# A change to a kernel

A Trainium2 kernel in Tile. Each change is traced through the code before it is run; then its result is given, and at the end why.

## The inputs

From the reference program:

~~~python
kernel_name = 'mk_conv_preact_d2_conv_nchw128_1a9ae1'
~~~

The reference program's inputs, by name, type and shape:

~~~text
x: float32 [16, 128, 64, 64]
L0_conv_g_pos: float32 [3, 128, 128, 3, 3]
L0_conv_g_neg: float32 [3, 128, 128, 3, 3]
L0_conv_bias: float32 [128]
L0_conv_input_factor: float32 []
L0_conv_output_factor: float32 []
L1_conv_Wq: float32 [64, 128]
L1_conv_Wk: float32 [64, 128]
L1_conv_Wv: float32 [64, 128]
L1_conv_B: float32 [64, 64]
L1_conv_Wm: float32 [128, 64]
~~~

## The kernel

This version passes the check below.

~~~python
from contextlib import ExitStack
import numpy as np
import concourse.bass as bass
import concourse.tile as tile
from concourse import mybir
from concourse._compat import with_exitstack
FP = mybir.dt.float32
I32 = mybir.dt.int32
I16 = mybir.dt.int16
I8 = mybir.dt.int8
AF = mybir.ActivationFunctionType
ALU = mybir.AluOpType
AX = mybir.AxisListType
LEVELS = 127.0
VOLT = 0.6 / 127.0
LIN = float(np.float32(0.01)) * 256.0 * VOLT
CUB = LIN * 0.1 * VOLT * VOLT
QMAX = 16.0 * 256.0
EPS = 1e-5
LAST = """
    xn0 xn1 kp0 qp0 vp0 ek0 qp1 ekv0 xn2 den0 num0 kp1 g0 u0 vp1 ek1 o10 ln0 den1 ekv1 ex0 xn3 kp2
    o20 g1 o30 num1 op0 ek2 u1 vp2 xa0 o11 ln1 xb0 ex1 den2 ekv2 o21 num2 qp2 g2 o31 kp3 op1 u2 ek3
    o12 ln2 vp3 xa1 ex2 xb1 den3 ekv3 o22 num3 qp3 g3 o32 u3 op2 ln3 o13 xa2 ex3 xb2 o23 o33 op3
    xa3 xb3
"""
RECIP = float(0x7EF311C7)
RSQRT = float(0x5F3759DF)
@with_exitstack
def conv_preact_kernel(
    ctx: ExitStack,
    tc: tile.TileContext,
    x: bass.AP,
    g_pos: bass.AP,
    g_neg: bass.AP,
    bias: bass.AP,
    in_f: bass.AP,
    out_f: bass.AP,
    wq_t: bass.AP,
    wk_t: bass.AP,
    wv_t: bass.AP,
    b_t: bass.AP,
    wm_t: bass.AP,
    out: bass.AP,
):
    nc = tc.nc
    B, C, H, W = x.shape
    IC = wq_t.shape[1]
    P = 128
    HW = H * W
    N = 512
    CH = 1024
    NCH = HW // CH
    NX = 2
    GS = C // 32
    T = H // 4
    W2 = W // 2
    RW = 2 * (W2 + 1)
    const = ctx.enter_context(tc.tile_pool(name="const", bufs=1))
    xpool = ctx.enter_context(tc.tile_pool(name="xp", bufs=NX))
    x2pool = ctx.enter_context(tc.tile_pool(name="x2", bufs=4))
    small = ctx.enter_context(tc.tile_pool(name="small", bufs=2))
    one = ctx.enter_context(tc.tile_pool(name="one", bufs=1))
    work = ctx.enter_context(tc.tile_pool(name="work", bufs=2))
    spool = ctx.enter_context(tc.tile_pool(name="sp", bufs=2))
    dpool = ctx.enter_context(tc.tile_pool(name="dp", bufs=4))
    ps = ctx.enter_context(tc.tile_pool(name="ps", bufs=1, space=bass.MemoryType.PSUM))
    ps_z = ctx.enter_context(tc.tile_pool(name="ps_z", bufs=2, space=bass.MemoryType.PSUM))
    nc.scalar.preload_act_table_set("natural_log_exp_and_others")
    def load(pool, b, q, nm, eng):
        t = pool.tile([P, CH], FP, tag="x", name=f"{nm}_{b}_{q}")
        eng.dma_start(t, x[b].rearrange("c h w -> c (h w)")[:, bass.ts(q, CH)])
        return t
    v = const.tile([P, 2, T, RW], FP, name="v")
    cd = const.tile([P, 4, T, 2 * W2], FP, name="cd")
    cs = const.tile([P, 4, T * W2], FP, name="cs")
    cq = const.tile([P, 4, T * W2], FP, name="cq")
    gmat = const.tile([P, T, 4, RW], FP, name="gmat")
    emat = const.tile([P, T, 2, RW], FP, name="emat")
    f = const.tile([P, 38, RW], FP, name="f")
    xfirst = [load(xpool, 0, 0, "xi", nc.sync), load(xpool, 0, 1, "xi", nc.scalar)]
    scratch = gmat.rearrange("p a b c -> p (a b c)")
    for q, eng in ((2, nc.sync), (3, nc.scalar)):
        t = scratch[:, (q - 2) * CH : (q - 1) * CH]
        eng.dma_start(t, x[0].rearrange("c h w -> c (h w)")[:, bass.ts(q, CH)])
        xfirst.append(t)
    inf = const.tile([P, 1], FP, name="inf")
    nc.gpsimd.dma_start(inf, in_f.partition_broadcast(P))
    ofs = const.tile([P, 1], FP, name="ofs")
    nc.gpsimd.dma_start(ofs, out_f.partition_broadcast(P))
    bias_sb = const.tile([P, 1], FP, name="bias_sb")
    nc.gpsimd.dma_start(bias_sb, bias)
    grp = const.tile([P, C // GS, GS], FP, name="grp")
    nc.gpsimd.memset(grp, 1.0 / GS)
    nc.gpsimd.affine_select(
        out=grp, in_=grp, compare_op=ALU.is_ge, fill=0.0, base=0,
        pattern=[[-GS, C // GS], [0, GS]], channel_multiplier=1,
    )
    nc.gpsimd.affine_select(
        out=grp, in_=grp, compare_op=ALU.is_ge, fill=0.0, base=GS - 1,
        pattern=[[GS, C // GS], [0, GS]], channel_multiplier=-1,
    )
    grp2 = grp.rearrange("p a b -> p (a b)")
    magic = const.tile([P, 1], FP, name="magic")
    nc.gpsimd.memset(magic, RECIP)
    ns = []
    for k in range(2):
        n = const.tile([P, 16, RW], I16, name=f"n_{k}")
        nc.gpsimd.memset(n, 0.0)
        ns.append(n)
    us, ud = [], []
    loaded = []
    def load_weights(i, g, gn):
        nc.sync.dma_start(g, g_pos[:, i].rearrange("c y x o -> c (y x) o"))
        (nc.scalar if i == 0 else nc.sync).dma_start(gn, g_neg[:, i].rearrange("c y x o -> c (y x) o"))
        loaded.append((g, gn))
    def weights(i):
        for _ in weight_steps(i):
            pass
    def weight_steps(i):
        g, gn = loaded[i]
        (nc.gpsimd if i == 0 else nc.vector).tensor_tensor(g, g, gn, ALU.subtract)
        u = const.tile([P, 4, 4, C], FP, name=f"us_{i}")
        w = const.tile([P, 2, 3, C], FP, name=f"ud_{i}")
        g0, g1, g2 = (g.rearrange("p (y x) o -> p x y o", x=3)[:, k] for k in range(3))
        r = gn.rearrange("p (x y) o -> p x y o", x=3)
        nc.scalar.activation(r[:, 1], g1, AF.Copy, scale=-1.0 / 6.0)
        yield
        nc.vector.tensor_tensor(r[:, 0], g0, g2, ALU.add)
        nc.vector.scalar_tensor_tensor(u[:, 0, 0:3], r[:, 0], -1.0 / 6.0, r[:, 1], ALU.mult, ALU.add)
        nc.vector.scalar_tensor_tensor(u[:, 1, 0:3], r[:, 0], -1.0 / 6.0, r[:, 1], ALU.mult, ALU.subtract)
        yield
        nc.vector.scalar_tensor_tensor(r[:, 2], g2, 4.0, g0, ALU.mult, ALU.add)
        nc.scalar.activation(r[:, 0], g1, AF.Copy, scale=1.0 / 12.0)
        nc.vector.scalar_tensor_tensor(u[:, 2, 0:3], r[:, 2], 1.0 / 24.0, r[:, 0], ALU.mult, ALU.add)
        nc.vector.scalar_tensor_tensor(u[:, 3, 0:3], r[:, 2], 1.0 / 24.0, r[:, 0], ALU.mult, ALU.subtract)
        nc.scalar.activation(w[:, 0], g0, AF.Copy, scale=0.25)
        nc.scalar.activation(w[:, 1], g2, AF.Copy)
        yield
        flat = lambda a: a.rearrange("p a o -> p (a o)")
        e = flat(g)[:, 0 : 4 * C].rearrange("p (a o) -> p a o", o=C)
        h = flat(g)[:, 4 * C : 8 * C].rearrange("p (a o) -> p a o", o=C)
        nc.vector.tensor_tensor(e, u[:, :, 0], u[:, :, 2], ALU.add)
        nc.scalar.activation(h, u[:, :, 1], AF.Copy, scale=0.5)
        nc.scalar.activation(u[:, :, 3], u[:, :, 2], AF.Copy, scale=-1.0)
        nc.vector.scalar_tensor_tensor(u[:, :, 1], e, 0.5, h, ALU.mult, ALU.add)
        nc.vector.scalar_tensor_tensor(u[:, :, 2], e, 0.5, h, ALU.mult, ALU.subtract)
        us.append(u)
        ud.append(w)
        yield
    def layer1_weights():
        w3 = const.tile([P, 3, IC], FP, name="w3")
        for k, src in enumerate((wq_t, wk_t, wv_t)):
            nc.scalar.dma_start(w3[:, k], src)
        wm = const.tile([P, C], FP, name="wm")
        braw = const.tile([P, IC], FP, name="braw")
        for h in range(2):
            nc.scalar.dma_start(wm[h * IC : (h + 1) * IC, :], wm_t)
            nc.scalar.dma_start(braw[h * IC : (h + 1) * IC, :], b_t)
        eb = const.tile([P, P], FP, name="eb")
        nc.gpsimd.memset(eb, 0.0)
        for h in range(2):
            r = slice(h * IC, (h + 1) * IC)
            nc.scalar.activation(eb[r, r], braw[r, :], AF.Exp)
        return w3[:, 0], w3[:, 1], w3[:, 2], wm, eb
    def group_norm(mean, ms, nm, factor=None, add=None, fill=lambda: None):
        sm = lambda k: small.tile([P, 1], FP, tag=k, name=k + nm)
        if add is not None:
            mb = sm("mb")
            nc.vector.tensor_tensor(mb, mean, add, ALU.add)
            mean = mb
        pm = ps_z.tile([P, N], FP, tag="z", name=f"pm{nm}")
        nc.tensor.matmul(pm[:, 0:1], grp2, mean, start=True, stop=True)
        fill()
        m = sm("m")
        nc.vector.tensor_copy(m, pm[:, 0:1])
        d = sm("d")
        nc.vector.tensor_tensor(d, mean, m, ALU.subtract)
        sq = sm("sq")
        nc.vector.scalar_tensor_tensor(sq, d, d, ms, ALU.mult, ALU.add)
        pv = ps_z.tile([P, N], FP, tag="z", name=f"pv{nm}")
        nc.tensor.matmul(pv[:, 0:1], grp2, sq, start=True, stop=True)
        fill()
        var = sm("v")
        nc.vector.tensor_scalar(var, pv[:, 0:1], EPS, None, ALU.add)
        y = sm("y")
        nc.vector.tensor_scalar(y.bitcast(I32), var.bitcast(I32), -0.5, RSQRT, ALU.mult, ALU.add)
        t = sm("t")
        s = sm("s")
        for k in range(3):
            nc.vector.scalar_tensor_tensor(t, y, y, var, ALU.mult, ALU.mult)
            nc.vector.tensor_scalar(t, t, -0.5, 1.5, ALU.mult, ALU.add)
            if k < 2:
                nc.vector.tensor_tensor(y, y, t, ALU.mult)
            elif factor is None:
                nc.vector.tensor_tensor(s, y, t, ALU.mult)
            else:
                nc.vector.scalar_tensor_tensor(s, y, t, factor, ALU.mult, ALU.mult)
        nb = sm("nb")
        if add is None:
            nc.vector.scalar_tensor_tensor(nb, m, -1.0, s, ALU.mult, ALU.mult)
        else:
            nc.vector.scalar_tensor_tensor(nb, add, m, s, ALU.subtract, ALU.mult)
        return s, nb
    class Input:
        def __init__(self, b):
            self.b = b
            self.st = small.tile([P, 2 * NCH, 6], FP, tag="stx", name=f"stx_{b}")
        def chunk(self, q, nm):
            return xfirst[q] if self.b == 0 else load(xpool, self.b, q, nm, nc.sync)
        def stats(self, q):
            t = self.chunk(q, "xi")
            for k in range(2):
                nc.vector.bn_stats(self.st[:, 2 * q + k, :], t[:, bass.ts(k, N)])
        def norm(self, fill=lambda: None):
            self.mv = small.tile([P, 2], FP, tag="mvx", name=f"mvx_{self.b}", bufs=3)
            nc.vector.bn_aggr(self.mv, self.st.rearrange("p a b -> p (a b)"))
            self.s, self.nb = group_norm(self.mv[:, 0:1], self.mv[:, 1:2], f"x_{self.b}", inf, fill=fill)
        def quantize(self, q, n, vector=False):
            t = self.chunk(q, "xj")
            if vector:
                for c in range(2):
                    nc.vector.tensor_scalar(
                        n[:, :, c * (W2 + 1) : c * (W2 + 1) + W2],
                        t.rearrange("p (r w c) -> p c r w", r=16, c=2)[:, c],
                        self.s, self.nb, ALU.mult, ALU.add,
                    )
            else:
                nc.scalar.activation(
                    n.rearrange("p r (c w) -> p r c w", c=2)[:, :, :, 0:W2],
                    t.rearrange("p (r w c) -> p r c w", r=16, c=2),
                    AF.Identity, bias=self.nb, scale=self.s,
                )
        def clip(self, q, n):
            n = n.rearrange("p r w -> p (r w)")
            nc.vector.tensor_scalar(n, n, LEVELS, -LEVELS, ALU.min, ALU.max)
        def square(self, q, n):
            if q == 0:
                nc.vector.memset(f[:, 0], 0.0)
            if q == 2:
                nc.scalar.activation(f[:, 0:5], f[:, 28:33], AF.Copy)
            if q == 3:
                nc.vector.memset(f[:, 37], 0.0)
            nc.scalar.activation(
                self.rows(q), n.rearrange("p r w -> p (r w)"), AF.Square, scale=float(np.sqrt(CUB))
            )
        def rows(self, q):
            r0 = (1, 17, 5, 21)[q]
            return f[:, r0 : r0 + 16].rearrange("p r w -> p (r w)")
        def value(self, q, n):
            fq = self.rows(q)
            nc.vector.scalar_tensor_tensor(fq, fq, LIN, n.rearrange("p r w -> p (r w)"), ALU.add, ALU.mult)
        def dac(self, q):
            n = ns[q % 2]
            self.quantize(q, n)
            self.clip(q, n)
            self.square(q, n)
            self.value(q, n)
        def span(self, k):
            t0, t1 = ((0, 7), (7, 16))[k]
            n = 4 * (t1 - t0)
            return slice(t0, t1), f[:, 2 : 2 + n], f[:, 0:n]
        def g_rows(self, k):
            t, hi, lo = self.span(k)
            nc.vector.tensor_tensor(
                gmat[:, t].rearrange("p t r w -> p (t r w)"),
                hi.rearrange("p r w -> p (r w)"), lo.rearrange("p r w -> p (r w)"), ALU.subtract,
            )
        def e_rows(self, k):
            t, hi, lo = self.span(k)
            tiles = lambda a: a.rearrange("p (t r) w -> p t r w", r=4)[:, :, 1:3]
            nc.vector.scalar_tensor_tensor(emat[:, t], tiles(lo), -4.0, tiles(hi), ALU.mult, ALU.add)
        def differences(self, k):
            self.g_rows(k)
            self.e_rows(k)
        def point(self, i, o):
            g, e = gmat, emat
            a, k, c = {
                0: (g[:, :, 0], -4.0, g[:, :, 2]),
                1: (e[:, :, 0], 1.0, e[:, :, 1]),
                2: (e[:, :, 0], -1.0, e[:, :, 1]),
                3: (g[:, :, 1], 2.0, g[:, :, 2]),
                4: (g[:, :, 1], -2.0, g[:, :, 2]),
                5: (g[:, :, 1], -4.0, g[:, :, 3]),
            }[i]
            nc.vector.scalar_tensor_tensor(o, a, k, c, ALU.mult, ALU.add)
        def pair(self, i):
            z = f[:, 0 : 2 * T]
            self.point(i + 1, z[:, T : 2 * T])
            self.point(i, z[:, 0:T])
            return self.columns(slice(i - 1, i + 1), z)
        def columns(self, k, z):
            ev, od = z[:, :, 0:W2], z[:, :, W2 + 1 : 2 * W2 + 1]
            flat = lambda a: a[:, k].rearrange("p i (t w) -> p (i t) w", w=W2)
            nc.vector.tensor_tensor(flat(cs), od, ev, ALU.add)
            nc.vector.tensor_tensor(flat(cq), od, ev, ALU.subtract)
            return nc.vector.tensor_tensor(
                cd[:, k].rearrange("p i t w -> p (i t) w"),
                z[:, :, 0 : 2 * W2], z[:, :, 1 : 2 * W2 + 1], ALU.subtract,
            )
    D = (W2, 0, W2 + 1, 1)
    def mm(o, w, r, start, stop):
        nc.tensor.matmul(
            o if len(r.shape) == 2 else o.rearrange("p (t w) -> p t w", w=W2), w, r,
            start=start, stop=stop, skip_group_check=True,
        )
    px = ps.tile([P, 4, N], FP, name="px")
    py = ps.tile([P, 2, N], FP, name="py")
    class Block:
        def __init__(self, b, i):
            self.b, self.i = b, i
            self.nm = f"{b}_{i}"
            self.sum, self.dif, self.ys = [None, None], [None, None], [None, None]
        def product(self, c, k, w, src, start=False, stop=False):
            i = self.pts[k]
            mm(px[:, 2 * c + k], us[self.i][:, i - 1, w], src(i - 1), start, stop)
        def first(self, h):
            self.pts = ((2, 1), (4, 3))[h]
            for k in range(2):
                self.product(0, k, 1, lambda i: cs[:, i], True, True)
            self.m1 = dpool.tile([P, 2, N], FP, tag="d", name=f"m1_{self.nm}_{h}")
            nc.scalar.activation(self.m1, px[:, 0:2], AF.Copy)
        def second(self):
            for k in range(2):
                self.product(0, k, 2, lambda i: cq[:, i], False, True)
            nc.scalar.activation(px[:, 2:4], px[:, 0:2], AF.Copy, scale=-1.0)
        def others(self, h):
            for k in range(2):
                self.product(0, k, 0, lambda i: cd[:, i, :, W2 : 2 * W2], False, True)
            for k in range(2):
                self.product(1, k, 3, lambda i: cd[:, i, :, 0:W2], False, True)
            s = spool.tile([P, 2, 2, N], FP, tag="s", name=f"s_{self.nm}_{h}")
            nc.scalar.activation(s[:, :, 0], px[:, 0:2], AF.Copy)
            nc.vector.scalar_tensor_tensor(s[:, :, 1], self.m1, 2.0, px[:, 2:4], ALU.mult, ALU.add)
            d = self.m1
            nc.vector.tensor_tensor(d, s[:, 1], s[:, 0], ALU.subtract)
            nc.vector.tensor_tensor(s[:, 1], s[:, 1], s[:, 0], ALU.add)
            self.sum[h], self.dif[h] = s[:, 1], d
        def rows(self, part):
            if self.i == 0:
                return self.acc[:, :, 1:3] if part == 0 else self.acc[:, :, 0:4:3]
            t = one.tile([P, T, 2, W], I16, tag=f"y{part}", name=f"y{part}_{self.nm}")
            return t
        def row(self, y, k):
            return y[:, :, k].rearrange("p t (w c) -> p c t w", c=2)
        def start_acc(self, acc):
            if self.i == 0:
                acc = one.tile([P, T, 4, W], I16, tag="acc", name=f"acc_{self.b}")
            self.acc = acc
            return acc
        def bounds(self, y, part):
            nc.vector.tensor_scalar(y, y, QMAX, -QMAX, ALU.min, ALU.max)
            if self.i == 0:
                nc.vector.tensor_scalar(y, y, 2.0, None, ALU.mult)
            else:
                a = self.acc[:, :, 1:3] if part == 0 else self.acc[:, :, 0:4:3]
                nc.vector.tensor_tensor(a, a, y, ALU.add)
        def row_bounds(self, h):
            y, a = self.yo[:, :, h], self.acc[:, :, 3 * h]
            nc.vector.tensor_scalar(y, y, QMAX, -QMAX, ALU.min, ALU.max)
            nc.vector.tensor_tensor(a, a, y, ALU.add)
        def t3(self, a):
            return a.rearrange("p c (t w) -> p c t w", w=W2)
        def seeds(self, h, y):
            self.ys[h] = y
            if h == 0:
                nc.vector.tensor_tensor(y, self.sum[0], self.sum[1], ALU.add)
            else:
                nc.vector.scalar_tensor_tensor(y, self.dif[1], 8.0, self.dif[0], ALU.mult, ALU.add)
        def middle(self):
            y = self.rows(0)
            for k, (a, z) in enumerate(((2.0, self.dif), (4.0, self.sum))):
                o, z0, z1 = self.row(y, k), self.t3(z[0]), self.t3(z[1])
                for c in range(2):
                    nc.vector.scalar_tensor_tensor(o[:, c], z1[:, c], a, z0[:, c], ALU.mult, ALU.add)
            self.bounds(y, 0)
        def outer(self, h, c):
            for t in range(3):
                d = D[t + c]
                mm(self.ys[h][:, c], ud[self.i][:, h, t], v[:, h, :, d : d + W2], False, t == 2)
        def take(self, h):
            if h == 0:
                self.yo = self.rows(1)
            nc.scalar.activation(self.row(self.yo, h), self.t3(self.ys[h]), AF.Copy)
    class End:
        def __init__(self, b, acc, mean):
            self.b, self.acc, self.mean = b, acc, mean
            self.m = 2 * NCH if b == B - 1 else NCH
            self.sums = small.tile([P, 2, self.m], FP, tag="sums", name=f"sums_{b}")
            self.nc = self.sm("negc")
            self.x2 = []
        def sm(self, k, n=1):
            return small.tile([P, n], FP, tag=k, name=f"{k}_{self.b}")
        def square(self, q, a, k):
            junk = work.tile([P, CH], I8, tag="junk", name=f"junk_{self.b}_{k}")
            if len(a.shape) == 2:
                o = junk
            else:
                n = a.shape[1] * a.shape[2] * a.shape[3]
                o = junk[:, 0:n].rearrange("p (t r w) -> p t r w", t=a.shape[1], r=a.shape[2])
            nc.scalar.activation(o, a, AF.Square, bias=self.nc, accum_out=self.sums[:, 1, k : k + 1])
        def chunk(self, q):
            t = x2pool.tile([P, CH], FP, tag="x", name=f"x2_{self.b}_{q}")
            self.x2.append(t)
            a = self.acc[:, 4 * q : 4 * q + 4].rearrange("p t r w -> p (t r w)")
            nc.scalar.activation(t, a, AF.Copy, scale=ofs, accum_out=self.sums[:, 0, q : q + 1])
            nc.gpsimd.dma_start(
                t, x[self.b].rearrange("c h w -> c (h w)")[:, bass.ts(q, CH)], accum_op=ALU.add
            )
            if q == 0:
                nc.vector.scalar_tensor_tensor(
                    self.nc, self.sums[:, 0, 0:1], -1.0 / CH, self.mean, ALU.mult, ALU.subtract
                )
        def load(self):
            self.x2 = [load(x2pool, self.b, q, "xr", nc.sync) for q in range(NCH)]
        def part(self, q, r, k):
            a = self.acc[:, 4 * q : 4 * q + 4, r]
            t = self.x2[q].rearrange("p (t r w) -> p t r w", t=4, r=4)[:, :, r]
            nc.vector.scalar_tensor_tensor(
                t, a, ofs, t, ALU.mult, ALU.add, accum_out=self.sums[:, 0, k : k + 1]
            )
            if k == 0:
                nc.vector.tensor_scalar(self.nc, self.sums[:, 0, 0:1], -1.0 / (CH * 3 // 4), None, ALU.mult)
            self.square(q, t, k)
        def norm(self):
            tot = self.sm("tot", 2)
            nc.vector.tensor_reduce(tot, self.sums, AX.X, ALU.add)
            nc.vector.tensor_scalar(tot, tot, 1.0 / HW, None, ALU.mult)
            if self.b < B - 1:
                nc.vector.tensor_tensor(tot[:, 0:1], tot[:, 0:1], self.mean, ALU.add)
            d = self.sm("dc")
            nc.vector.tensor_tensor(d, tot[:, 0:1], self.nc, ALU.add)
            neg = self.sm("neg")
            nc.vector.scalar_tensor_tensor(neg, d, d, tot[:, 1:2], ALU.mult, ALU.subtract)
            ms = self.sm("ms")
            nc.vector.tensor_scalar(ms, neg, -1.0, None, ALU.mult)
            return group_norm(tot[:, 0:1], ms, f"y_{self.b}", add=bias_sb)
    class Pair:
        def __init__(self, b, p, x2, s, nb):
            self.b, self.p, self.x2, self.s, self.nb = b, p, x2[p], s, nb
        def ps(self, nm):
            return ps_z.tile([P, N], FP, tag="z", name=f"{nm}_{self.b}_{self.p}")
        def sb(self, nm):
            return one.tile([P, N], FP, tag=nm, name=f"{nm}_{self.b}_{self.p}")
        def two(self):
            t = one.tile([P, 2, N], FP, tag="gu", name=f"gu_{self.b}_{self.p}")
            return t[:, 0], t[:, 1]
        def project(self, w, nm):
            t = self.ps(nm)
            for h in range(2):
                nc.tensor.matmul(
                    t[h * IC : (h + 1) * IC, :], w, self.xn[:, bass.ts(h, N)], start=True, stop=True
                )
            return t
        def norm(self):
            self.xn = one.tile([P, CH], FP, tag="xn", name=f"xn_{self.b}_{self.p}")
            nc.scalar.activation(self.xn, self.x2, AF.Identity, bias=self.nb, scale=self.s)
        def keys(self):
            kp = self.project(wk, "kp")
            vq = self.project(wv, "vp")
            self.ek = self.sb("ek")
            nc.scalar.activation(self.ek, kp, AF.Exp)
            self.ekv = self.sb("ekv")
            nc.vector.tensor_tensor(self.ekv, self.ek, vq, ALU.mult)
        def sums(self):
            den = self.ps("den")
            nc.tensor.matmul(den, eb, self.ek, start=True, stop=True)
            num = self.ps("num")
            nc.tensor.matmul(num, eb, self.ekv, start=True, stop=True)
            g, u = self.two()
            nc.scalar.activation(g.bitcast(I32), den.bitcast(I32), AF.Identity, bias=magic, scale=-1.0)
            nc.vector.tensor_tensor(u, g, den, ALU.mult)
            nc.scalar.activation(u, u, AF.Ln)
            nc.scalar.activation(u, u, AF.Exp, scale=-1.0)
            self.o = self.sb("o")
            nc.vector.tensor_tensor(self.o, g, num, ALU.mult)
            nc.vector.tensor_tensor(self.o, self.o, u, ALU.mult)
        def query(self, nxt):
            qp = self.project(wq, "qp")
            nc.vector.tensor_tensor(self.o, self.o, qp, ALU.mult)
            if nxt is not None:
                nxt.norm()
        def result(self):
            b, p = self.b, self.p
            t = one.tile([P, CH], FP, tag="gu", name=f"r_{b}_{p}")
            for h in range(2):
                op = self.ps(f"op{h}")
                r = slice(h * IC, (h + 1) * IC)
                nc.tensor.matmul(op, wm[r, :], self.o[r, :], start=True, stop=True)
                nc.scalar.activation(t[:, bass.ts(h, N)], op, AF.Identity, bias=bias_sb)
            nc.gpsimd.dma_start(self.x2, t, accum_op=ALU.add)
            nc.sync.dma_start(out[b].rearrange("c h w -> c (h w)")[:, bass.ts(p, CH)], self.x2)
    class LastPair(Pair):
        def __init__(self, b, p, x2, s, nb, z):
            super().__init__(b, p, x2, s, nb)
            self.z, self.q = z, py[:, p % 2]
            t = spool.tile([P, 4, N], FP, tag="s", name=f"t_{b}_{p}")
            self.eks, self.ekvs, self.gs, self.us = (t[:, k] for k in range(4))
            self.os = dpool.tile([P, 2, N], FP, tag="d", name=f"o_{b}_{p}")[:, 0]
            self.x = cd[:, p].rearrange("p t w -> p (t w)")
        def two_halves(self, o, w):
            for h in range(2):
                nc.tensor.matmul(o[h * IC : (h + 1) * IC, :], w, self.x[:, bass.ts(h, N)], start=True, stop=True)
        def xn(self):
            nc.scalar.activation(self.x, self.x2, AF.Identity, bias=self.nb, scale=self.s)
        def kp(self):
            self.two_halves(px[:, 0], wk)
        def vp(self):
            self.two_halves(px[:, 1], wv)
        def qp(self):
            self.two_halves(self.q, wq)
        def ek(self):
            nc.scalar.activation(self.eks, px[:, 0], AF.Exp)
        def ekv(self):
            nc.vector.tensor_tensor(self.ekvs, self.eks, px[:, 1], ALU.mult)
        def den(self):
            nc.tensor.matmul(self.z[0], eb, self.eks, start=True, stop=True)
        def num(self):
            nc.tensor.matmul(self.z[1], eb, self.ekvs, start=True, stop=True)
        def g(self):
            nc.scalar.activation(
                self.gs.bitcast(I32), self.z[0].bitcast(I32), AF.Identity, bias=magic, scale=-1.0
            )
        def u(self):
            nc.vector.tensor_tensor(self.us, self.gs, self.z[0], ALU.mult)
        def ln(self):
            nc.scalar.activation(self.us, self.us, AF.Ln)
        def ex(self):
            nc.scalar.activation(self.us, self.us, AF.Exp, scale=-1.0)
        def o1(self):
            nc.vector.tensor_tensor(self.os, self.gs, self.z[1], ALU.mult)
        def o2(self):
            nc.vector.tensor_tensor(self.os, self.os, self.us, ALU.mult)
        def o3(self):
            nc.vector.tensor_tensor(self.os, self.os, self.q, ALU.mult)
        def op(self):
            for h in range(2):
                r = slice(h * IC, (h + 1) * IC)
                nc.tensor.matmul(px[:, 2 + h], wm[r, :], self.os[r, :], start=True, stop=True)
        def add(self, h):
            p = self.p
            xj = self.x2[:, bass.ts(h, N)]
            nc.vector.scalar_tensor_tensor(xj, px[:, 2 + h], bias_sb, xj, ALU.add, ALU.add)
            nc.sync.dma_start(
                out[self.b].rearrange("c h w -> c (h w)")[:, p * CH + h * N : p * CH + (h + 1) * N], xj
            )
        def xa(self):
            self.add(0)
        def xb(self):
            self.add(1)
    def layer1_last(b, x2, s, nb):
        z = [ps_z.tile([P, N], FP, tag="z", name=f"z_{k}_last") for k in range(2)]
        pairs = {}
        with tc.manual_schedule(
            engines={mybir.EngineType.PE, mybir.EngineType.DVE, mybir.EngineType.Activation}
        ):
            for e in LAST.split():
                k, p = e[:-1], int(e[-1])
                if p not in pairs:
                    pairs[p] = LastPair(b, p, x2, s, nb, z)
                getattr(pairs[p], k)()
    def layer1_steps(b, x2, s, nb):
        pairs = [Pair(b, p, x2, s, nb) for p in range(NCH)]
        pairs[0].norm()
        for p, pair in enumerate(pairs):
            yield pair.keys
            yield pair.sums
            yield lambda: pair.query(pairs[p + 1] if p + 1 < NCH else None)
            yield pair.result
    wtile = lambda p, nm: p.tile([P, 9, C], FP, tag="s" if p is spool else "x", name=nm)
    load_weights(0, wtile(spool, "g_0"), wtile(spool, "gn_0"))
    wq, wk, wv, wm, eb = layer1_weights()
    for i in (1, 2):
        load_weights(i, wtile(x2pool, f"g_{i}"), wtile(x2pool, f"gn_{i}"))
    zero = dpool.tile([P, 2, N], FP, tag="d", name="zero")
    nc.gpsimd.memset(zero, 0.0)
    for o in (px[:, 2], px[:, 3], py[:, 0], py[:, 1]):
        nc.tensor.matmul(o, grp2, zero[:, 0], start=True, stop=True)
    cur = Input(0)
    nq = ns + [one.tile([P, 16, RW], I16, tag=f"y{k}", name=f"n_{2 + k}") for k in range(2)]
    for n in nq[2:]:
        nc.gpsimd.memset(n, 0.0)
    with tc.manual_schedule(engines={mybir.EngineType.DVE, mybir.EngineType.Activation}):
        w = weight_steps(0)
        for q in range(NCH):
            cur.stats(q)
        next(w)
        nc.vector.tensor_scalar(inf, inf, LEVELS, None, ALU.mult)
        cur.norm(lambda: next(w))
        cur.quantize(0, nq[0])
        cur.quantize(1, nq[1], vector=True)
        cur.clip(1, nq[1])
        cur.clip(0, nq[0])
        cur.square(1, nq[1])
        cur.square(0, nq[0])
        cur.quantize(2, nq[2])
        cur.quantize(3, nq[3])
        cur.value(1, nq[1])
        cur.value(0, nq[0])
        cur.clip(2, nq[2])
        cur.differences(0)
        cur.clip(3, nq[3])
        cur.square(2, nq[2])
        cur.square(3, nq[3])
        next(w)
        cur.value(2, nq[2])
        cur.value(3, nq[3])
        cur.e_rows(1)
        z = [spool.tile([P, T, RW], FP, tag="s", name=f"z_{k}") for k in range(2)]
        for k in (1, 0):
            cur.point(1 + k, z[k])
            cur.columns(slice(k, k + 1), z[k])
        cur.g_rows(1)
        last = cur.pair(3)
        nc.vector.tensor_scalar(ofs, ofs, 1.0 / 128.0, None, ALU.mult)
    cur.point(0, v[:, 0])
    cur.point(5, v[:, 1])
    steps = iter(())
    def step():
        f_ = next(steps, None)
        if f_ is not None:
            f_()
    prev = None
    accs, means = {}, {}
    nxt = None
    end = None
    for c in range(B + 1):
        if c == B:
            end = End(c - 1, accs[c - 1], None)
            end.load()
        for i in range(3):
            for h in range(2):
                k = 2 * i + h
                blk = None
                if c < B:
                    if h == 0:
                        cblk = Block(c, i)
                        accs[c] = cblk.start_acc(accs.get(c))
                    blk = cblk
                    blk.first(h)
                if prev is not None:
                    if c < B or h == 0:
                        prev.seeds(h, py)
                    if c == B and h == 0:
                        prev.seeds(1, px[:, 2:4])
                    if h == 0:
                        prev.middle()
                step()
                if prev is not None:
                    prev.outer(h, 0)
                if blk is not None:
                    blk.second()
                if prev is not None:
                    prev.outer(h, 1)
                    prev.take(h)
                    if h == 1 and c < B:
                        prev.bounds(prev.yo, 1)
                step()
                if c == B - 1 and k > 1:
                    step()
                if blk is not None:
                    blk.others(h)
                step()
                if c == 0 and k < 2:
                    with tc.issue_after(last.ins):
                        weights(k + 1)
                if 0 < c < B and k < 2:
                    cur.point(5 * k, v[:, k])
                if c + 1 < B:
                    if k == 0:
                        nxt = Input(c + 1)
                        with tc.issue_after(last.ins):
                            nxt.stats(0)
                            nxt.stats(1)
                    elif k == 1:
                        with tc.issue_after(last.ins):
                            nxt.stats(2)
                            nxt.stats(3)
                        nxt.norm()
                        means[c + 1] = nxt.mv[:, 0:1]
                    elif k == 2:
                        nxt.dac(0)
                        nxt.dac(1)
                    elif k == 3:
                        nxt.differences(0)
                        nxt.dac(2)
                        nxt.dac(3)
                    elif k == 4:
                        nxt.differences(1)
                        nxt.pair(1)
                    else:
                        nxt.pair(3)
                        cur = nxt
                if c == 0 and k == 0:
                    means[0] = cur.mv[:, 0:1]
                if c == B and k < 2:
                    prev.row_bounds(k)
                    for q in range(NCH):
                        end.part(q, slice(0, 3) if k == 0 else slice(3, 4), q + NCH * k)
                    if k == 1:
                        layer1_last(c - 1, end.x2, *end.norm())
                elif k == 1 and c > 0:
                    end = End(c - 1, accs.pop(c - 1), means.pop(c - 1))
                    for q in range(NCH):
                        end.chunk(q)
                    for q in range(NCH):
                        end.square(q, end.x2[q], q)
                    steps = layer1_steps(c - 1, end.x2, *end.norm())
                if h == 1:
                    prev = blk
                if c == B and k == 1:
                    break
def kernel(**inputs):
    import concourse.bacc as _bacc
    from concourse.bass_utils import run_bass_kernel_spmd as _run
    a = {n: np.asarray(v) for n, v in inputs.items()}
    laid = {
        "x": a["x"],
        "g_pos": a["L0_conv_g_pos"].transpose(2, 0, 3, 4, 1),
        "g_neg": a["L0_conv_g_neg"].transpose(2, 0, 3, 4, 1),
        "bias": a["L0_conv_bias"].reshape(-1, 1),
        "in_f": a["L0_conv_input_factor"].reshape(1, 1),
        "out_f": a["L0_conv_output_factor"].reshape(1, 1),
        "wq_t": a["L1_conv_Wq"].T,
        "wk_t": a["L1_conv_Wk"].T,
        "wv_t": a["L1_conv_Wv"].T,
        "b_t": a["L1_conv_B"].T,
        "wm_t": a["L1_conv_Wm"].T,
    }
    nc = _bacc.Bacc("TRN2", target_bir_lowering=False, num_devices=1)
    arrays, args = {}, []
    for name, v in laid.items():
        v = np.ascontiguousarray(v)
        arrays[f"in_{name}_dram"] = v
        args.append(
            nc.dram_tensor(f"in_{name}_dram", v.shape, mybir.dt.from_np(v.dtype), kind="ExternalInput").ap()
        )
    args.append(nc.dram_tensor("out_0_dram", laid["x"].shape, FP, kind="ExternalOutput").ap())
    with tile.TileContext(nc) as tc:
        conv_preact_kernel(tc, *args)
    r = _run(nc, [arrays], core_ids=[0])
    return r.results[0]["out_0_dram"]
~~~

## The check

Each version is built for the chip and then run in the instruction-level simulator with its race detector on. The run must end, and the outputs must be finite and agree with the reference within bounds. A version can fail by a data race, a semaphore race, a deadlock, NaN or inf, wrong values, a read of memory that it has not written, or a refusal by the build. The simulator fills memory that was never written with NaN and refuses most reads of bytes that still belong to an earlier tile. Tile gives a tile its slot at its first write; tiles of one tag take their slots in the order in which the code first writes them, while other ready work may be reordered; a deadlock over slots is found when the kernel is built.

## Change 1, to the kernel above

~~~diff
--- before.py
+++ after.py
@@ -18,10 +18,10 @@
 QMAX = 16.0 * 256.0
 EPS = 1e-5
 LAST = """
-    xn0 xn1 kp0 qp0 vp0 ek0 qp1 ekv0 xn2 den0 num0 kp1 g0 u0 vp1 ek1 o10 ln0 den1 ekv1 ex0 xn3 kp2
-    o20 g1 o30 num1 op0 ek2 u1 vp2 xa0 o11 ln1 xb0 ex1 den2 ekv2 o21 num2 qp2 g2 o31 kp3 op1 u2 ek3
-    o12 ln2 vp3 xa1 ex2 xb1 den3 ekv3 o22 num3 qp3 g3 o32 u3 op2 ln3 o13 xa2 ex3 xb2 o23 o33 op3
-    xa3 xb3
+    xn0 kp0 xn2 vp0 ek0 den0 xn1 qp0 g0 kp1 ek1 ekv0 u0 vp1 xn3 den1 g1 num0 kp2 ln0 ekv1 ex0 o10
+    ek2 u1 o20 ln1 ex1 num1 den2 kp3 o11 vp2 g2 o30 u2 o21 ekv2 ln2 ek3 op0 xb0 den3 qp1 g3 xa0 ex2
+    num2 u3 o31 ln3 o12 vp3 op1 qp2 o22 ekv3 xa1 num3 ex3 xb1 o32 o13 o23 qp3 op2 o33 xa2 xb2 op3 xa3
+    xb3
 """
 RECIP = float(0x7EF311C7)
 RSQRT = float(0x5F3759DF)
@@ -287,12 +287,16 @@
             z = f[:, 0 : 2 * T]
             self.point(i + 1, z[:, T : 2 * T])
             self.point(i, z[:, 0:T])
-            return self.columns(slice(i - 1, i + 1), z)
-        def columns(self, k, z):
+            self.column_sums(slice(i - 1, i + 1), z)
+            return self.column_differences(slice(i - 1, i + 1), z)
+        def flat(self, a, k):
+            return a[:, k].rearrange("p i (t w) -> p (i t) w", w=W2)
+        def column_sums(self, k, z):
             ev, od = z[:, :, 0:W2], z[:, :, W2 + 1 : 2 * W2 + 1]
-            flat = lambda a: a[:, k].rearrange("p i (t w) -> p (i t) w", w=W2)
-            nc.vector.tensor_tensor(flat(cs), od, ev, ALU.add)
-            nc.vector.tensor_tensor(flat(cq), od, ev, ALU.subtract)
+            nc.vector.tensor_tensor(self.flat(cs, k), od, ev, ALU.add)
+        def column_differences(self, k, z):
+            ev, od = z[:, :, 0:W2], z[:, :, W2 + 1 : 2 * W2 + 1]
+            nc.vector.tensor_tensor(self.flat(cq, k), od, ev, ALU.subtract)
             return nc.vector.tensor_tensor(
                 cd[:, k].rearrange("p i t w -> p (i t) w"),
                 z[:, :, 0 : 2 * W2], z[:, :, 1 : 2 * W2 + 1], ALU.subtract,
@@ -493,7 +497,8 @@
         def __init__(self, b, p, x2, s, nb, z):
             super().__init__(b, p, x2, s, nb)
             self.z, self.q = z, py[:, p % 2]
-            t = spool.tile([P, 4, N], FP, tag="s", name=f"t_{b}_{p}")
+            t = (scratch[:, 0 : 4 * N], scratch[:, 4 * N : 8 * N], emat.rearrange("p a b c -> p (a b c)"))[p % 3]
+            t = t[:, 0 : 4 * N].rearrange("p (k n) -> p k n", n=N)
             self.eks, self.ekvs, self.gs, self.us = (t[:, k] for k in range(4))
             self.os = dpool.tile([P, 2, N], FP, tag="d", name=f"o_{b}_{p}")[:, 0]
             self.x = cd[:, p].rearrange("p t w -> p (t w)")
@@ -608,7 +613,9 @@
         z = [spool.tile([P, T, RW], FP, tag="s", name=f"z_{k}") for k in range(2)]
         for k in (1, 0):
             cur.point(1 + k, z[k])
-            cur.columns(slice(k, k + 1), z[k])
+            cur.column_sums(slice(k, k + 1), z[k])
+        for k in (1, 0):
+            cur.column_differences(slice(k, k + 1), z[k])
         cur.g_rows(1)
         last = cur.pair(3)
         nc.vector.tensor_scalar(ofs, ofs, 1.0 / 128.0, None, ALU.mult)
~~~

### Trace

1. The diff, hunk by hunk.
 - `LAST`: a new order for the steps of the four `LastPair` objects. It touches px banks 0 to 3, py banks 0 and 1, both "z" tiles, and `cd[:, p]`.
 - `pair`/`columns`: `columns` is split into `column_sums` (writes `cs`) and `column_differences` (writes `cq` and `cd`), with a helper `flat(a, k)`.
 - `LastPair.__init__`: the four work rows leave pool tag "s" and become views of `gmat` (two halves) and `emat`, picked by `p % 3`.
 - Start-up: both `column_sums` are issued first, then both `column_differences`, so z[0] and z[1] are live together.

2. Completeness of `LAST`. Each pair needs xn kp vp qp ek ekv den num g u ln ex o1 o2 o3 op xa xb, which is 18 names. Pair 0 reads xn kp vp ek den qp g ekv u num ln ex o1 o2 o3 op xb xa, which is 18. Pairs 1, 2 and 3 also count to 18, for 72 in all. `e[:-1]` turns "o10" into `o1` of pair 0, and "xb3" into `xb` of pair 3. No name is missing or doubled.

3. Is any value consumed before it is produced inside one pair?
 - Pair 0: `ekv0` follows `vp0` and `ek0`; `num0` follows `ekv0`; `u0` follows `g0`; `ln0`, `ex0`, `o10`, `o20`, `o30`, `op0` follow in that order, with `qp0` long before `o30`.
 - Pair 1: `ex1` and `o11` precede `o21`; `qp1` precedes `o31`; `op1` follows.
 - Pair 2: `ekv2` precedes `num2`, `ex2` and `o12` precede `o22`, and `qp2` precedes `o32`.
 - Pair 3: `num3 ex3 ... o13 o23 qp3 op2 o33 ... op3 xa3 xb3`.
 Every producer is ahead.

4. Does a shared PSUM bank get overwritten between pairs? The overwriting step must come after the last reader in the printed order.
 - px 0: `ek0` before `kp1`, `ek1` before `kp2`, `ek2` before `kp3`.
 - px 1: `ekv0 u0 vp1`; `ekv1` before `vp2`; `ekv2` before `vp3`.
 - z[0]: `u0` before `den1`, `u1` before `den2`, `u2` before `den3`.
 - z[1]: `o10` before `num1`, `o11` before `num2`, `o12` before `num3`.
 - py 0: `o30` before `qp2`. py 1: `o31` before `qp3`.
 - px 2 and 3: `xb0` and `xa0` before `op1`; `xa1` and `xb1` before `op2`; `xa2 xb2 op3`.
 Tile therefore sees the intended read-then-write pairs and can order them across engines. The value hazard is absent in all ten resources.

5. Bank collisions: the Trainium skill's PSUM page says two engines on one bank and quadrant collide, and different row tiles must not write one bank together. `op` uses rows 0:64 into px 2 and rows 64:128 into px 3, which are different banks. `two_halves` uses K=128 with column tiles on disjoint partitions. Engine pairs on one bank are all tracked dependences, since these are Tile tiles and no wait is hand-written.

6. New work rows: do they fit? `C = 128`, `H = W = 64` (`x` is [16, 128, 64, 64]; `T*W2` must equal N=512, which matches T=16, W2=32) give RW = 66. `gmat` holds 16*4*66 = 4224 floats, and 8N = 4096 fits. `emat` holds 16*2*66 = 2112, and 4N = 2048 fits. The slice `t[:, 0 : 4 * N]` then splits as k=4, n=512. `bitcast(I32)` keeps the 4-byte size. ScalarE and VectorE write SBUF and TensorE reads it, all legal, and every offset is a multiple of 4 bytes.

7. Pairs 0 and 3 share `scratch[:, 0:2048]`. Can pair 3 destroy live rows of pair 0?
 - `ek3` overwrites the row last read by `den0` and `ekv0`, both far earlier.
 - `ekv3` overwrites the row last read by `num0`, earlier.
 - `g3` overwrites the row last read by `o10`, earlier.
 - `u3` overwrites the row last read by `o20`, earlier.
 Pair 1 owns 2048:4096 and pair 2 owns `emat`, with no overlap.

8. Is anyone still using `gmat` or `emat` for the convolution? Readers are `point` calls. For batch B-1 these come at `c = B-2` (k 4 and 5, the `pair` calls) and at `c = B-1` through `cur.point(5 * k, v[:, k])` with k 0 and 1. At `c == B` the guard `0 < c < B` is false and no `Input` is built. `outer` reads `v` and `ud`. The first `ek0` is traced after all of these, and both buffers are single const tiles, so the write-after-read is tracked through the view. Closed.

9. Pool "d": pairs are created in order 0, 2, 1, 3, while first writes come as `o10 o11 o12 o13`. Slots go at first write and there are 4 for 4 tiles. Earlier holders (`m1`, the `dif` views) end with `seeds` and `middle`, traced before. No slot wait points forward.

10. `xn2` now precedes `xn1`. `self.x` is `cd[:, p]`, a separate 1024-float plane for each p; the last conv readers of `cd` are `others` at `c = B-1`. `xa`/`xb` write `x2[p]` only after every `xn`, since `xn3` precedes `op0`.

11. Start-up: can z[0] and z[1] both hold a slot? Tag "s" has 2 slots, held earlier by `g_0` and `gn_0`. The `next(w)` calls number one, two through `cur.norm(lambda: next(w))` (two `fill()` calls), and one after `square(3)`: four, the last yield. All reads of g and gn are thus traced before `point(2, z[1])`. z_1 takes one slot and z_0 the other; neither needs the other's release. The next "s" tile comes in `others`, after the differences.

12. Split functions: `column_differences` recomputes `ev` and `od`, calls `self.flat(cq, k)` with both arguments, and returns the `cd` instruction, so `last.ins` holds. No caller of `columns` remains. z[1] is not altered by `point(1, z[0])`. In `pair`, sums and differences read the same f rows before anything rewrites them. `cs`, `cq` and `cd` receive the same values as before.

13. Weighing: no fault was met in order, slots, size or names. The riskiest new access is pair 3 rewriting pair 0's rows in `scratch[:, 0 : 4 * N]`; the string closes it by placing `o20` ahead of `ek3`, `g3` and `u3`. The forecast is that the check passes.

Verdict before the run: it passes the check (chance of passing: 92 in 100).

### Result

The version passed the check. It also gave the right result on a Trainium2 chip.

## Why change 1 passed

A near version deadlocked:

~~~text
DeadlockException: Deadlock detected!
Tile t_15_2_7636 (needed by I-7654, InstActivation from kernel.py::516) is waiting for a slot of tag 's' of pool 'sp' (bufs=2); all of that tag's slots are held by t_15_0_7623, t_15_1_7626.
If the tiles on a line above must be live at the same time, raise bufs= for their tag or give some of them another tag.
  line 744, in kernel: with tile.TileContext(nc) as tc:
~~~

From that version to this one:

~~~diff
--- before.py
+++ after.py
@@ -19,8 +19,8 @@
 EPS = 1e-5
 LAST = """
-    xn0 xn1 kp0 ek0 vp0 kp1 xn2 den0 ekv0 num0 ek1 vp1 g0 u0 den1 kp2 qp0 g1 ln0 ek2 ekv1 o10 u1
-    num1 vp2 o11 ex0 ln1 den2 ekv2 ex1 g2 o20 o21 o30 qp1 num2 xn3 u2 op0 o31 ln2 xb0 vp3 op1 o12
-    ex2 xa0 kp3 qp2 ek3 den3 xb1 o22 ekv3 num3 o32 op2 xa1 g3 u3 o13 ln3 xb2 ex3 o23 qp3 o33 op3 xa2
-    xb3 xa3
+    xn0 kp0 xn2 vp0 ek0 den0 xn1 qp0 g0 kp1 ek1 ekv0 u0 vp1 xn3 den1 g1 num0 kp2 ln0 ekv1 ex0 o10
+    ek2 u1 o20 ln1 ex1 num1 den2 kp3 o11 vp2 g2 o30 u2 o21 ekv2 ln2 ek3 op0 xb0 den3 qp1 g3 xa0 ex2
+    num2 u3 o31 ln3 o12 vp3 op1 qp2 o22 ekv3 xa1 num3 ex3 xb1 o32 o13 o23 qp3 op2 o33 xa2 xb2 op3 xa3
+    xb3
 """
 RECIP = float(0x7EF311C7)
@@ -498,5 +498,6 @@
             super().__init__(b, p, x2, s, nb)
             self.z, self.q = z, py[:, p % 2]
-            t = spool.tile([P, 4, N], FP, tag="s", name=f"t_{b}_{p}")
+            t = (scratch[:, 0 : 4 * N], scratch[:, 4 * N : 8 * N], emat.rearrange("p a b c -> p (a b c)"))[p % 3]
+            t = t[:, 0 : 4 * N].rearrange("p (k n) -> p k n", n=N)
             self.eks, self.ekvs, self.gs, self.us = (t[:, k] for k in range(4))
             self.os = dpool.tile([P, 2, N], FP, tag="d", name=f"o_{b}_{p}")[:, 0]
~~~

`ek2` is the place where the near version stopped: it is the first write to pair 2's work rows, while pair 0's are still in use. In the near version those rows were `spool.tile(..., tag="s")` with two slots, held by `t_15_0` and `t_15_1`. Its order reads `ln0 ek2 ekv1 o10 u1 num1 vp2 o11 ex0 ... o20`. `t_15_0` is free only after `o20`, which needs `ex0`. Yet `ex0` is an Activation step placed behind `ek2` in the order fixed by `tc.manual_schedule`. `t_15_1` offers no way out, since it is free only after `o21`, which needs `ex1`, also behind `ek2`. The Activation `I-7654` is `ek2`, because no other step makes the first write to `t_15_2`, so it waits for a release behind itself. The rule comes from the message: all slots of the tag are held.

This version differs in both lines. `(scratch[:, 0 : 4 * N], scratch[:, 4 * N : 8 * N], emat...)[p % 3]` gives pair 2 `emat`, with no slot to wait for. The new `LAST` also puts `ex0` before `ek2`. Either line alone: not run. Only pairs 0 and 3 share rows, and `o20` (with `num0` for the `ekvs` row) precedes pair 3's rewrites, so those dependences point backwards. The kernel before the change kept tag "s" but placed `ex0` and `o20` ahead of `ek2`.

The trace in hindsight. Step 7 decided it: only pairs 0 and 3 share work rows, and each row's last reader precedes its rewrite; steps 6 and 8 supplied the room and the end of convolution use. The trace never compared `ek2` with pair 0's release under the old tag "s", which is the fault the near run shows, so its account of what the views prevent is incomplete.

Step 4 is false in "absent in all ten resources": its list holds eight, namely px 0 to 3, two "z" tiles and py 0 and 1. Its ordering pairs recount correctly.

The result settles the doubts on start-up slots in step 11 and on reuse of `gmat` and `emat` in step 8, on chip as well.

To carry over. When a hand-fixed engine order is changed around rotating tiles, check that each first write needing a slot comes after every same-engine step that an old holder's release depends on, and that no step of that release stands, in its own engine's fixed order, behind a step that needs the first write; if the tiles become fixed views, check instead that each row's last reader precedes its rewrite.
